# A change to a kernel

A Trainium2 kernel in raw Bass. Each change is traced through the code before it is run; then its result is given, and at the end why.

## The inputs

The reference program's inputs, by name, type and shape:

~~~text
x: float32 [1, 256, 512]
ctx_2048: float32 [1, 4096, 512]
L0_xattn_wq: float32 [512, 512]
L0_xattn_bq: float32 [512]
L0_xattn_wkv: float32 [1024, 512]
L0_xattn_bkv: float32 [1024]
L0_xattn_wp: float32 [512, 512]
L0_xattn_bp: float32 [512]
L0_attn_weight_qkv: float32 [3072, 512]
L0_attn_weight_proj: float32 [512, 2048]
L0_ffn_w_gate_up: float32 [4096, 512]
L0_ffn_w_down: float32 [512, 2048]
~~~

## The kernel

This version passes the check below. Parts that the changes do not touch are left out, as marked.

~~~python
from contextlib import ExitStack
import numpy as np
import concourse.bass as bass
from concourse import mybir
F32 = mybir.dt.float32
F32R = mybir.dt.float32r
BF16 = mybir.dt.bfloat16
ALU = mybir.AluOpType
ACT = mybir.ActivationFunctionType
AX = mybir.AxisListType
P = 128
N = 256
NT = N // P
D = 512
KT = D // P
M = 4096
H = 16
DH = D // H
HPG = P // DH
SPLIT_ROWS = 3 * DH
SUM_CHUNKS = (0, 1, 2, 4, 5, 6)
NSUMS = len(SUM_CHUNKS) - 1
SUMS_BEFORE = (-2, -1, 0, None, 1, 1, 2, None)
MAX_ROWS = 2
MT = M // P
CHUNKS = MT // 4
CW = 4 * N
XSCALE = float(DH) ** -0.5
NKV = 4
QPG = 4
HD = 128
SSCALE = float(HD) ** -0.5
MASKED = -3.0e38
BLOCKS = NT * (NT + 1) // 2
MAGIC = 12582912.0
QMAX = 127.0
QMIN_SCALE = 1e-8
EPS = 1e-5
CTX0 = 2
NCTX = M // D
SK = CTX0 + NCTX
SV = SK + 1
SQ0 = SK + 2
FF0 = SQ0 + 2 * NKV
FF_UNITS = 4
NSTREAM = FF0 + 3 * FF_UNITS
class Order:
    def __init__(self, eng, sem):
        self.eng, self.sem, self.base, self.n, self.start = eng, sem, 0, 0, 0
    def step(self, instruction):
        instruction.then_inc(self.sem, 1)
        self.n += 1
        self.eng.wait_ge(self.sem, self.base + self.n)
    def enter(self, done_before, i, steps):
        self.base, self.n, self.steps = done_before + i * steps, 0, steps
    def leave(self, done_before, iterations):
        assert self.n == self.steps, (self.n, self.steps)
        self.base, self.n = done_before + iterations * self.steps, 0
def positive(value):
    return not isinstance(value, int) or value > 0
def wait(eng, sem, value):
    if positive(value):
        eng.wait_ge(sem, value)
def perceiver(nc, x_in, stream, wq_in, wp_in, bias_cols, bias_rows, out):
    with ExitStack() as ctx:
        def sem(name):
            return ctx.enter_context(nc.semaphore(name))
        def sb(name, shape, dt, scope=None):
            return (scope or ctx).enter_context(nc.sbuf_tensor(name, shape, dt))
        kh_dram = nc.dram_tensor("kh_scratch", [D, M], F32, kind="Internal").ap()
        kl_dram = nc.dram_tensor("kl_scratch", [D, M], F32, kind="Internal").ap()
        qh_dram = nc.dram_tensor("qh_scratch", [D, N], F32, kind="Internal").ap()
        ql_dram = nc.dram_tensor("ql_scratch", [D, N], F32, kind="Internal").ap()
        f_ring = [sb(f"f_ring{i}", [P, KT, D], F32) for i in range(2)]
        h_ring = [sb(f"h_ring{i}", [P, KT, D], F32R) for i in range(2)]
        l_ring = [sb(f"l_ring{i}", [P, KT, D], F32R) for i in range(2)]
        x_cur = sb("x_cur", [P, NT, D], F32)
        x_hat = sb("x_hat", [P, NT, D], F32)
        o_all = sb("o_all", [P, NT, D], F32)
        biases = sb("biases", [P, 2 * KT], F32)
        bv_row = sb("bv_row", [P, D], F32)
        swp_row = sb("swp_row", [P, D], F32)
        wp_t = sb("wp_t", [P, KT, D], BF16)
        ident = sb("ident", [P, P], F32)
# ... lines 85 to 92 left out
        tok_s = sb("tok_s", [P, NT], F32)
# ... lines 94 to 108 left out
                wq_t = sb("wq_t", [P, KT, D], BF16, prep)
                ones = sb("ones", [P, P], F32, prep)
                diag = sb("diag", [P, KT, P], F32, prep)
                sx_row = sb("sx_row", [P, N], F32, prep)
                in_q = sb("in_q", [P, NT, D], BF16, prep)
                in_t = sb("in_t", [P, KT, N], BF16, prep)
                w_amax = sb("w_amax", [P, KT], F32, prep)
                w_inv = sb("w_inv", [P, KT], F32, prep)
                wq_s = sb("wq_s", [P, KT], F32, prep)
# ... lines 118 to 167 left out
        ps = ctx.enter_context(nc.psum_tensor("ps", [P, 8, 512], F32))
        def bank(i):
            return ps[:, i, :]
        wkv_raw = v_all[:].rearrange("p h m d -> p (h m d)")[:, 0:2 * KT * D].rearrange(
            "p (w k n) -> p w k n", w=2, k=KT)
# ... lines 173 to 176 left out
        f_loaded = [sem(f"f_loaded{i}") for i in range(3)]
        h_ready, l_ready = sem("h_ready"), sem("l_ready")
        piece_loaded = [sem(f"piece_loaded{kt}") for kt in range(KT)]
        piece_h, piece_l, wv_loaded = sem("piece_h"), sem("piece_l"), sem("wv_loaded")
        x_loaded, rows_loaded, w_loaded = sem("x_loaded"), sem("rows_loaded"), [sem("w_loaded0"), sem("w_loaded1")]
        biases_loaded = sem("biases_loaded")
        w_used = sem("w_used")
        consts_ready = sem("consts_ready")
# ... lines 185 to 187 left out
        quant_ready, tr_done, tr_evac = sem("quant_ready"), sem("tr_done"), sem("tr_evac")
        diag_ready, row_done, row_evac = sem("diag_ready"), sem("row_done"), sem("row_evac")
# ... lines 190 to 219 left out
        def slot(s):
            return s % 2 if s < FF0 else (s - FF0 + 2) % 3
        def uses(s):
            return sum(slot(r) == slot(s) for r in range(CTX0 + 1, s + 1))
        def load(sp, s, which):
            sp.dma_start(f_ring[which][:], stream[s]).then_inc(f_loaded[which], 16)
        def high(act, s, which, loads):
            act.wait_ge(f_loaded[which], 16 * loads)
            nc.scalar.copy(h_ring[which][:], f_ring[which][:]).then_inc(h_ready, 1)
        def low(dve, s, which):
            dve.wait_ge(h_ready, s + 1)
            nc.vector.tensor_tensor(l_ring[which][:], f_ring[which][:], h_ring[which][:].bitcast(F32),
                                    ALU.subtract).then_inc(l_ready, 1)
        def seen_keys(st):
            return slice(st * P, st * P + (st + 1) * P)
        def key_bank(c, g):
            return bank(g if isinstance(c, int) and c == 0 else g % 2)
        def value_bank(c, mt):
            return bank((4 if isinstance(c, int) and c == 0 else 2) + mt % 2)
        def first_pieces(kt):
            return ((wkv_raw[:, 0, kt, :], wkv_h[0][:, kt, :], wkv_l[0][:, kt, :]),
                    (f_ring[0][:, kt, :], h_ring[0][:, kt, :], l_ring[0][:, kt, :]))
        def wait_piece(eng, kt, piece, chunk, n):
            if kt < KT - 1:
                eng.wait_ge(piece, 2 * kt + n)
            else:
                eng.wait_ge(chunk, n)
        def three_pass(out_ap, lh, ll, rh, rl, start, stop):
            nc.tensor.matmul(out_ap, lh, rh, start=start, stop=False)
            nc.tensor.matmul(out_ap, lh, rl, start=False, stop=False)
            return nc.tensor.matmul(out_ap, ll, rh, start=False, stop=stop)
        def row_statistics(order, t):
            order.step(nc.vector.bn_stats(stats[:, t, :], x_cur[:, t, :]))
            order.step(nc.vector.bn_aggr(mean_var[:, t, :], stats[:, t, :]))
            nc.vector.tensor_scalar_add(var_eps[:, t:t + 1], mean_var[:, t, 1:2], EPS).then_inc(var_ready, 1)
        def normalize_rows(dve, nth):
            for t in range(NT):
                dve.wait_ge(rstd_ready, NT * nth + t + 1)
                nc.vector.tensor_scalar(x_hat[:, t, :], x_cur[:, t, :], mean_var[:, t, 0:1], rstd[:, t:t + 1],
                                        ALU.subtract, ALU.mult).then_inc(xhat_ready, 1)
        def quantize(order, values, biggest, scale, inverse, tiles):
            order.step(nc.vector.tensor_reduce(biggest, values, axis=AX.X, op=ALU.max,
                                               apply_absolute_value=True))
            scales(order, biggest, scale, inverse)
            for t in range(tiles):
                order.step(nc.vector.tensor_scalar(values[:, t, :], values[:, t, :], inverse[:, t:t + 1],
                                                   MAGIC, ALU.mult, ALU.add))
            order.step(nc.vector.tensor_scalar(values, values, MAGIC, QMAX, ALU.subtract, ALU.min))
        def scales(order, biggest, scale, inverse):
            order.step(nc.vector.tensor_scalar(scale, biggest, 1.0 / QMAX, QMIN_SCALE, ALU.mult, ALU.max))
            order.step(nc.vector.reciprocal(inverse, scale))
        def quantize_tokens(order, values, tok_q, heads_maxima=None):
            order.step(nc.vector.tensor_reduce(amax[:], values[:] if heads_maxima is None else heads_maxima[:],
                                               axis=AX.X, op=ALU.max, apply_absolute_value=True))
            scales(order, amax[:], tok_s[:], tok_inv[:])
            for t in range(NT):
                order.step(nc.vector.tensor_scalar(values[:, t, :], values[:, t, :], tok_inv[:, t:t + 1],
                                                   MAGIC, ALU.mult, ALU.add))
                order.step(nc.vector.tensor_scalar(values[:, t, :], values[:, t, :], MAGIC, QMAX,
                                                   ALU.subtract, ALU.min))
                nc.vector.tensor_scalar_max(tok_q[:, t, :], values[:, t, :], -QMAX).then_inc(quant_ready, 1)
        def transpose_tokens(t, tok_q):
            to = bank(4 + t).bitcast(BF16).rearrange("p (k n) -> p k n", n=P)
            for kt in range(KT):
                last = nc.tensor.transpose(to[:, kt, :], tok_q[:, t, kt * P:(kt + 1) * P], ident_b[:])
            return last
        def maximum_row_bank():
            return bank(5)[SPLIT_ROWS:SPLIT_ROWS + MAX_ROWS, 0:N]
        def merge_bank():
            return bank(5)
        def maximum_bank(j):
            return bank((6, 4, 6)[j] if j < 3 else 4 + j % 3)
        def is_last(g):
            return isinstance(g, int) and g == NKV - 1
        def is_last_unit(u):
            return isinstance(u, int) and u == FF_UNITS - 1
        def needs_third(u):
            return not isinstance(u, int) or u + 2 < FF_UNITS
        @block.sync
        def _(sp):
            for kt in range(KT):
                sp.dma_start(wkv_raw[:, 0, kt, :], stream[0][:, kt, :]).then_inc(piece_loaded[kt], 16)
                sp.dma_start(f_ring[0][:, kt, :], stream[CTX0][:, kt, :]).then_inc(piece_loaded[kt], 16)
            sp.dma_start(wkv_raw[:, 1], stream[1]).then_inc(wv_loaded, 16)
            load(sp, CTX0 + 1, 1)
            sp.wait_ge(l_ready, CTX0)
            load(sp, CTX0 + 2, 0)
            def load_wp(half):
                sp.wait_ge(w_used, half + 1)
                sp.dma_start((o_all, w_raw)[half][:], wp_in.rearrange("(o p) i -> p o i", p=P)[
                    :, 2 * half:2 * half + 2, :]).then_inc(w_loaded[half], 16)
            def store_q():
                for g in range(KT):
# ... lines 313 to 316 left out
            def load_q(to, done, h):
                for r, src in enumerate((qh_dram, qh_dram, ql_dram)):
                    sp.dma_start(to[r * DH:(r + 1) * DH, :].bitcast(F32), src[bass.ts(h, DH), :]).then_inc(done, 16)
# ... lines 320 to 329 left out
            def context_chunk(i, k):
                c = 2 * i + k
                last = isinstance(i, int) and c == NCTX - 1
                if k == 0 and not (isinstance(i, int) and i == 0):
                    load_k0(i - 1)
                for g in range(KT):
                    if k == 1 and g == 0 and not (isinstance(i, int) and i == 0):
                        sp.wait_ge(k0_loaded, 48 * i)
                    sp.wait_ge(kh_evac, 4 * c + g + 1)
                    sp.dma_start(kh_dram[g * P:(g + 1) * P, bass.ts(c, D)],
                                 kh_buf[:, g, :].bitcast(F32)).then_inc(k_stored[g], 16)
                    sp.wait_ge(kl_evac, 4 * c + g + 1)
                    sp.dma_start(kl_dram[g * P:(g + 1) * P, bass.ts(c, D)],
                                 kl_buf[:, g, :].bitcast(F32)).then_inc(k_stored[g], 16)
                    if isinstance(i, int) and c == 1 and g < 2:
                        load_wp(g)
                    if last and g == 0:
                        load_k0(NCTX // 2 - 1)
                    if g == 1:
                        sp.wait_ge(l_ready, c + 4)
                        load(sp, c + 5, 1 - k)
# ... lines 351 to 367 left out
            def load_v(p, h):
                sp.dma_start(v_head[p][:], v_all[:, h, :, :]).then_inc(vh_loaded[p], 16)
# ... lines 370 to 409 left out
        def _(pool):
            order = Order(pool, pool_order)
            def inverse_roots(nth):
                for t in range(NT):
                    pool.wait_ge(var_ready, NT * nth + t + 1)
                    nc.gpsimd.tensor_tensor(rstd[:, t:t + 1], var_eps[:, t:t + 1], minus_half[:, t:t + 1],
                                            ALU.pow).then_inc(rstd_ready, 1)
            order.step(nc.gpsimd.memset(minus_half[:], -0.5))
            for tile in (ident, ident_b):
                order.step(nc.gpsimd.memset(tile[:], 0.0))
            nc.gpsimd.memset(ones[:], 1.0).then_inc(consts_ready, 1)
            for tile in (ident, ident_b):
                nc.gpsimd.affine_select(out=tile[:], in_=tile[:], compare_op=ALU.not_equal, fill=1.0, base=0,
                                        pattern=[[-1, P]], channel_multiplier=1).then_inc(consts_ready, 1)
            nc.gpsimd.memset(ones_col[:], 1.0).then_inc(ones_set, 1)
            inverse_roots(0)
            pool.wait_ge(ql_ready, KT)
            pool.wait_ge(ones_set, 1)
            nc.gpsimd.memset(k_stack[0][SPLIT_ROWS:P, :].bitcast(F32), 1.0).then_inc(ones_set, 1)
            pool.wait_ge(k_done, KT * NCTX)
            pool.wait_ge(ones_set, 2)
            nc.gpsimd.memset(k_stack[1][SPLIT_ROWS:P, :].bitcast(F32), 1.0).then_inc(ones_set, 1)
            def sum_chunks(h, p):
                for n, c in enumerate(SUM_CHUNKS[1:]):
                    pool.wait_ge(exp_done, 8 * h + c + 1)
                    if n == 0:
                        wait(pool, sums_used, h - 1)
                    else:
                        pool.wait_ge(sums_done, NSUMS * h + n)
                    nc.gpsimd.tensor_tensor(p_sum[:, p, :], p_ring[:, 0, :] if n == 0 else p_sum[:, p, :],
                                            p_ring[:, c % 4, :], ALU.add).then_inc(sums_done, 1)
            for g in range(KT):
                pool.wait_ge(k_stored[g], 32 * NCTX)
            for h in range(2):
                sum_chunks(h, h)
            with pool.Fori(1, H // 2 - 1) as i:
                sum_chunks(2 * i, 0)
                sum_chunks(2 * i + 1, 1)
            sum_chunks(H - 2, 0)
            pool.wait_ge(o_done, NT * H)
            order.step(nc.gpsimd.memset(mask[:], 0.0))
            nc.gpsimd.affine_select(out=mask[:], in_=mask[:], compare_op=ALU.is_ge, fill=MASKED, base=0,
                                    pattern=[[-1, P]], channel_multiplier=1).then_inc(mask_ready, 1)
            inverse_roots(1)
            pool.wait_ge(linl_ready, 4)
            def copy_group(g):
                wait(pool, av_done, 4 * g)
                nc.gpsimd.tensor_copy(vg_h[:], vs_h[:, :, bass.ts(g, HD)].bitcast(F32)).then_inc(vg_ready, 1)
                nc.gpsimd.tensor_copy(vg_l[:], vs_l[:, :, bass.ts(g, HD)].bitcast(F32)).then_inc(vg_ready, 1)
            def low_part(s, w):
                pool.wait_ge(h_ready, s + 1)
                nc.gpsimd.tensor_tensor(l_ring[w][:], f_ring[w][:], h_ring[w][:].bitcast(F32),
                                        ALU.subtract).then_inc(l_ready, 1)
            copy_group(0)
            with pool.Fori(0, NKV - 1) as g:
                low_part(2 * g + SQ0 + 2, 0)
                copy_group(g + 1)
                low_part(2 * g + SQ0 + 3, 1)
            low_part(FF0, 2)
            inverse_roots(2)
        @block.scalar
        def _(act):
            for kt in range(KT):
                act.wait_ge(piece_loaded[kt], 32)
                for raw, h, _ in first_pieces(kt):
                    nc.scalar.copy(h, raw).then_inc(piece_h if kt < KT - 1 else h_ready, 1)
                if kt == 0:
                    act.dma_start(biases[:], bias_cols).then_inc(biases_loaded, 16)
                    act.dma_start(x_cur[:], x_in.rearrange("(t p) d -> p t d", p=P)).then_inc(x_loaded, 16)
            for half in range(2):
                act.dma_start((o_all, w_raw)[half][:], wq_in.rearrange("(o p) i -> p o i", p=P)[
                    :, 2 * half:2 * half + 2, :]).then_inc(w_loaded[half], 16)
            act.dma_start(bv_row[:], bias_rows[:, 0:D]).then_inc(rows_loaded, 16)
            act.dma_start(bp_row[:], bias_rows[:, D:2 * D]).then_inc(rows_loaded, 16)
            act.wait_ge(biases_loaded, 16)
            def evacuate_tokens(transposed_before, tok_t):
                for t in range(NT):
                    act.wait_ge(tr_done, transposed_before + t + 1)
                    nc.scalar.copy(tok_t[:, :, t * P:(t + 1) * P], bank(4 + t).bitcast(BF16).rearrange(
                        "p (k n) -> p k n", n=P)[:, 0:KT, :]).then_inc(tr_evac, 1)
            def evacuate_transposed(count, banks, to):
                act.wait_ge(tr_done, count)
                for i, b in enumerate(banks):
                    per = KT // len(banks)
                    nc.scalar.copy(to[:, per * i:per * (i + 1), :].rearrange("p k n -> p (k n)"),
                                   bank(b).bitcast(BF16)).then_inc(tr_evac, 1)
            def context_chunk(i, k):
                c = 2 * i + k
                first, second = (isinstance(i, int) and c == n for n in range(2))
                if not first:
                    act.wait_ge(v_done, 4 * c)
                    high(act, c + 3, 1 - k, i + 1)
                if first:
                    act.wait_ge(wv_loaded, 16)
                    nc.scalar.copy(wkv_h[1][:], wkv_raw[:, 1]).then_inc(h_ready, 1)
                for g in range(KT):
                    act.wait_ge(k_done, 4 * c + g + 1)
                    wait(act, k_stored[g], 32 * c)
                    nc.scalar.activation(kh_buf[:, g, :], key_bank(c, g), ACT.Identity,
                                         bias=biases[:, KT + g:KT + g + 1]).then_inc(kh_evac, 1)
                if first:
                    high(act, CTX0 + 1, 1, 1)
                if second:
                    evacuate_tokens(0, in_t)
                    evacuate_transposed(3, (5, 6), wq_t)
                for mt in range(4):
                    if second and mt == 3:
                        evacuate_transposed(4, (7, 4), wp_t)
                    act.wait_ge(v_done, 4 * c + mt + 1)
                    nc.scalar.copy(v_all[:, :, 4 * c + mt, :],
                                   value_bank(c, mt).rearrange("p (h d) -> p h d", d=DH)).then_inc(v_evac, 1)
                if second:
                    act.wait_ge(row_done, 1)
                    nc.scalar.copy(swp_row[:], bank(5)).then_inc(row_evac, 1)
                    act.wait_ge(row_done, 2)
                    nc.scalar.copy(sx_row[:], bank(6)[:, 0:N]).then_inc(row_evac, 1)
            context_chunk(0, 0)
            context_chunk(0, 1)
            with act.Fori(1, NCTX // 2) as i:
                context_chunk(i, 0)
                context_chunk(i, 1)
            def evacuate_output(h):
                act.wait_ge(sums_used, h + 1)
                nc.scalar.copy(o_t[:], bank(7)).then_inc(ot_evac, 1)
            def maximum_row(h, p):
                act.wait_ge(mrow_done, h + 1)
                nc.scalar.copy(q_stack[p][SPLIT_ROWS:SPLIT_ROWS + MAX_ROWS, :], maximum_row_bank()).then_inc(mrow_ready, 1)
            def exponentials(h, first=False):
                for c in range(CHUNKS):
                    if c == 2 and not first:
# ... lines 540 to 564 left out
            def flat(ap):
                return ap.rearrange("p a n -> p (a n)")
# ... lines 567 to 575 left out
            def scaled_query(u):
                nc.scalar.activation(flat(qt_h[:, 2 * u:2 * u + 2, :]), bank(4 + u), ACT.Copy,
                                     scale=SSCALE).then_inc(linh_ready, 1)
# ... lines 579 to 599 left out
                def output_high(j):
                    act.wait_ge(av_done, 4 * g + j + 1)
                    nc.scalar.copy(ot_h[:, j, :], bank(3)[:, 0:N]).then_inc(oth_ready, 1)
# ... lines 603 to 662 left out
            def silu(u, v):
                act.wait_ge(gu_done, 4 * u + 2 * v + 1)
                wait(act, hid_ready, 2 * u + v - 1)
                nc.scalar.activation(gate[:, v, :], bank(v), ACT.Silu).then_inc(gate_ready, 1)
# ... lines 667 to 693 left out
        def _(dve):
            order = Order(dve, dve_order)
            for kt in range(KT):
                for n, (raw, h, l) in enumerate(first_pieces(kt)):
                    wait_piece(dve, kt, piece_h, h_ready, n + 1)
                    nc.vector.tensor_tensor(l, raw, h.bitcast(F32), ALU.subtract).then_inc(
                        piece_l if kt < KT - 1 else l_ready, 1)
            dve.wait_ge(biases_loaded, 16)
            def quantize_weight_half(nth, scales):
                half = nth % 2
                raw = (o_all, w_raw)[half]
                dve.wait_ge(w_loaded[half], 16 * (nth // 2 + 1))
                quantize(order, raw[:], w_amax[:, 0:2], scales[:, 2 * half:2 * half + 2], w_inv[:, 0:2], 2)
                nc.vector.tensor_scalar_max(w_q[nth // 2][:, 2 * half:2 * half + 2, :], raw[:], -QMAX).then_inc(w_used, 1)
                dve.wait_ge(w_used, nth + 1)
            def weight_and_token_rows():
                dve.wait_ge(consts_ready, 3)
                for o in range(KT):
                    nc.vector.tensor_scalar(diag[:, o, :], ident[:], wp_s[:, o:o + 1], None,
                                            ALU.mult).then_inc(diag_ready, 1)
                dve.wait_ge(row_done, 1)
                for t in range(NT):
                    nc.vector.tensor_scalar(diag[:, t, :], ident[:], tok_s[:, t:t + 1], None,
                                            ALU.mult).then_inc(diag_ready, 1)
            def split_queries():
                dve.wait_ge(row_evac, 2)
                for g in range(KT):
                    dve.wait_ge(q_done, g // 2 + 1)
                    at = slice((g % 2) * N, (g % 2 + 1) * N)
                    order.step(nc.vector.scalar_tensor_tensor(
                        out=q_f, in0=bank(7 if g < 2 else 4)[:, at], scalar=wq_s[:, g:g + 1], in1=sx_row[:],
                        op0=ALU.mult, op1=ALU.mult))
                    nc.vector.tensor_scalar(qh_buf[:, g, :].bitcast(F32R), q_f, biases[:, g:g + 1], None,
                                            ALU.add).then_inc(qh_ready, 1)
                    dve.wait_ge(qh_ready, g + 1)
                    nc.vector.scalar_tensor_tensor(out=ql_buf[:, g, :].bitcast(F32R), in0=q_f, scalar=biases[:, g:g + 1],
                                                   in1=qh_buf[:, g, :], op0=ALU.add,
                                                   op1=ALU.subtract).then_inc(ql_ready, 1)
                    dve.wait_ge(ql_ready, g + 1)
            def k_low(c, g):
                dve.wait_ge(kh_evac, 4 * c + g + 1)
                nc.vector.scalar_tensor_tensor(out=kl_buf[:, g, :], in0=key_bank(c, g),
                                               scalar=biases[:, KT + g:KT + g + 1],
                                               in1=kh_buf[:, g, :].bitcast(F32), op0=ALU.add,
                                               op1=ALU.subtract).then_inc(kl_evac, 1)
            dve.wait_ge(h_ready, CTX0 + 1)
            nc.vector.tensor_tensor(wkv_l[1][:], wkv_raw[:, 1], wkv_h[1][:].bitcast(F32),
                                    ALU.subtract).then_inc(l_ready, 1)
            for g in range(KT):
                k_low(0, g)
            dve.wait_ge(x_loaded, 16)
            for t in range(NT):
                row_statistics(order, t)
            normalize_rows(dve, 0)
            dve.wait_ge(xhat_ready, NT)
            low(dve, CTX0 + 1, 1)
            quantize_tokens(order, x_hat, in_q)
            quantize_weight_half(0, wq_s)
            k_low(1, 0)
            low(dve, CTX0 + 2, 0)
            k_low(1, 1)
            quantize_weight_half(1, wq_s)
            k_low(1, 2)
            k_low(1, 3)
            for nth in (2, 3):
                quantize_weight_half(nth, wp_s)
            dve.wait_ge(rows_loaded, 32)
            for t in range(NT):
                order.step(nc.vector.tensor_tensor(x_cur[:, t, :], x_cur[:, t, :], bp_row[:], ALU.add))
            weight_and_token_rows()
            split_queries()
            def first_maxima(first, last, mc0=0):
                for j in range(first, last):
                    dve.wait_ge(max_done, 2 * mc0 + j + 1)
                    nc.vector.reduce_max(m_part[:, mc0 + j // NT, j % NT:j % NT + 1], bank(4 + j % 2),
                                         AX.X).then_inc(max_read, 1)
# ... lines 770 to 774 left out
            def context_chunk(i, k):
                c = 2 * i + k
                for g in range(KT):
                    k_low(c, g)
                    if g == 1:
                        low(dve, c + 3, 1 - k)
                if k == 0:
                    first_maxima(0, 4, 2 * i - 2)
# ... lines 783 to 808 left out
            def output_maximum(part, first, last):
                dve.wait_ge(o_done, NT * last)
                order.step(nc.vector.tensor_reduce(a_part[:, :, part], o_all[:, :, first * DH:last * DH], axis=AX.X,
                                                   op=ALU.max, apply_absolute_value=True))
# ... lines 813 to 855 left out
            def flat(ap):
                return ap.rearrange("p a n -> p (a n)")
            def low_of(to, whole, high_part, done):
                nc.vector.tensor_tensor(to, whole, high_part.bitcast(F32), ALU.subtract).then_inc(done, 1)
# ... lines 860 to 889 left out
            def invert(j, g):
                dve.wait_ge(pe_ready, 8 * g + 2 * j + 2)
                wait(dve, pn_ready, 8 * g + 2 * j - 2)
                nc.vector.reciprocal(s_inv[:, j % 2, :], s_sum[:, j % 2, :]).then_inc(inv_ready, 1)
            def group(g):
                first, more = isinstance(g, int) and g == 0, not is_last(g)
                def transposed_low(j):
                    dve.wait_ge(pth_ready, 4 * g + j + 1)
                    low_of(pt_l[:, j % 2, :], bank(2)[:, 0:BLOCKS * P], pt_h[:, j % 2, :], ptl_ready)
                def output_low(j):
                    dve.wait_ge(oth_ready, 4 * g + j + 1)
                    low_of(ot_l[:, j, :], bank(3)[:, 0:N], ot_h[:, j, :], otl_ready)
                def next_query(u):
                    dve.wait_ge(linh_ready, 2 * g + 7 + u)
                    scaled_query_low(u)
# ... lines 905 to 976 left out
        def _(pe):
            def at128(t):
                return slice(t * P, (t + 1) * P)
            def keep_busy(count, to):
                for _ in range(count):
                    nc.tensor.matmul(bank(to)[:, 0:P], ident[:], ident[:], start=True, stop=True)
            def split_chunk(s):
                pe.wait_ge(h_ready, s + 1)
                pe.wait_ge(l_ready, s + 1)
            def transpose_weights(which, banks):
                for kt in range(KT):
                    to = bank(banks[kt // 2]).bitcast(BF16)
                    for ot in range(KT):
                        last = nc.tensor.transpose(to[:, (kt % 2) * D + ot * P:(kt % 2) * D + (ot + 1) * P],
                                                   w_q[which][:, ot, at128(kt)], ident_b[:])
                return last
            def prepare_queries():
                pe.wait_ge(consts_ready, 3)
                for t in range(NT):
                    pe.wait_ge(quant_ready, t + 1)
                    transpose_tokens(t, in_q).then_inc(tr_done, 1)
                pe.wait_ge(w_used, 2)
                pe.wait_ge(tr_evac, NT)
                transpose_weights(0, (5, 6)).then_inc(tr_done, 1)
            def transpose_wp():
                pe.wait_ge(w_used, 4)
                pe.wait_ge(tr_evac, 4)
                transpose_weights(1, (7, 4)).then_inc(tr_done, 1)
            def project_queries():
                pe.wait_ge(diag_ready, KT)
                nc.tensor.matmul(bank(5), ones[:], diag[:].rearrange("p a n -> p (a n)"), start=True,
                                 stop=True).then_inc(row_done, 1)
                pe.wait_ge(diag_ready, KT + NT)
                nc.tensor.matmul(bank(6)[:, 0:N], ones[:], diag[:, 0:NT, :].rearrange("p a n -> p (a n)"),
                                 start=True, stop=True).then_inc(row_done, 1)
                pe.wait_ge(tr_evac, 6)
                for g in range(KT):
                    to = bank(7 if g < 2 else 4)[:, (g % 2) * N:(g % 2 + 1) * N]
                    for kt in range(KT):
                        last = nc.tensor.matmul(to, wq_t[:, kt, at128(g)], in_t[:, kt, :], start=kt == 0,
                                                stop=kt == KT - 1)
                    if g % 2 == 1:
                        last.then_inc(q_done, 1)
            def first_maximum_tile(j, k_at, read):
                wait(pe, max_read, read)
                nc.tensor.matmul(bank(4 + j % 2), q_max[0][0:SPLIT_ROWS, at128(j % NT)],
                                 k_stack[0][0:SPLIT_ROWS, k_at], start=True, stop=True).then_inc(max_done, 1)
            def maxima(h, p, loads, first, last):
                for j in range(first, last):
# ... lines 1026 to 1037 left out
                    nc.tensor.matmul(maximum_bank(j), q_max[p][0:SPLIT_ROWS, at128(j % NT)],
                                     k_stack[p][0:SPLIT_ROWS, j // NT * D:(j // NT + 1) * D],
                                     start=True, stop=True).then_inc(max_done, 1)
            def context_chunk(i, k):
                c = 2 * i + k
                first, second, last_one = (isinstance(i, int) and c == n for n in (0, 1, NCTX - 1))
                if not first:
                    split_chunk(c + CTX0)
                def key_block(g, kt):
                    return three_pass(key_bank(c, g), wkv_h[0][:, kt, at128(g)], wkv_l[0][:, kt, at128(g)],
                                      h_ring[k][:, kt, :], l_ring[k][:, kt, :], kt == 0, kt == KT - 1)
                if first:
                    for kt in range(KT):
                        wait_piece(pe, kt, piece_h, h_ready, 2)
                        wait_piece(pe, kt, piece_l, l_ready, 2)
                        for g in range(KT):
                            last = key_block(g, kt)
                            if kt == KT - 1:
                                last.then_inc(k_done, 1)
                else:
                    for g in range(KT):
                        wait(pe, kl_evac, 4 * c + g - 1)
                        for kt in range(KT):
                            last = key_block(g, kt)
                        last.then_inc(k_done, 1)
                if first:
                    split_chunk(CTX0)
                if second:
                    pe.wait_ge(v_evac, 4)
                    prepare_queries()
                for mt in range(4):
                    if second and mt == 3:
                        transpose_wp()
                    wait(pe, v_evac, 4 * c + mt - 1)
                    for kt in range(KT):
                        last = three_pass(value_bank(c, mt), h_ring[k][:, kt, at128(mt)], l_ring[k][:, kt, at128(mt)],
                                          wkv_h[1][:, kt, :], wkv_l[1][:, kt, :], kt == 0, kt == KT - 1)
                    last.then_inc(v_done, 1)
                    if k == 0 and not first:
                        if mt == 0:
                            pe.wait_ge(qm_loaded[0], 48)
                            pe.wait_ge(k0_loaded, 48 * i)
                            pe.wait_ge(ql_ready, KT)
                        first_maximum_tile(mt, bass.ts(2 * i - 2 + mt // NT, D), 0 if mt < 2 else 4 * i - 5 + mt)
                    if last_one and mt in (1, 2):
                        pe.wait_ge(k0_loaded, 48 * 4)
                        for j in (10 + 2 * mt, 11 + 2 * mt):
                            first_maximum_tile(j, slice(j // NT * D, (j // NT + 1) * D), j - 1)
                    if last_one and mt == 3:
                        maxima(1, 1, 1, 0, 2)
                if k == 1 and not second:
                    pe.wait_ge(max_read, 4 * i)
                if second:
                    project_queries()
            pe.wait_ge(consts_ready, 3)
            keep_busy(10, 7)
            context_chunk(0, 0)
            context_chunk(0, 1)
            with nc.tensor.Fori(1, NCTX // 2 - 1) as i:
# ... lines 1097 to 1139 left out
            def summed_denominators(h, p):
                pe.wait_ge(sums_done, NSUMS * h + NSUMS)
                denominators(p_sum[:, p, :]).then_inc(sums_used, 1)
# ... lines 1143 to 1149 left out
                def next_maxima(start, end):
                    maxima(h + 1, 1 - p, next_loads, start, end)
                def score(c):
                    scores(h, p, loads, c)
                def value(c):
                    values(h, p, loads, c)
# ... lines 1156 to 1307 left out
                def projection(t, j, w, stop=False):
                    return three_pass(bank(6 + t), ot_h[:, j, at128(t)], ot_l[:, j, at128(t)], h_ring[w][:, j, :],
                                      l_ring[w][:, j, :], first and j == 0, stop)
# ... lines 1311 to 1390 left out
def kernel(**inputs):
    import concourse.bacc as bacc
    from concourse.bass_utils import run_bass_kernel_spmd
    def array(name):
        return np.asarray(inputs[name])
    def packed(weight_t):
        return weight_t.reshape(KT, P, D).transpose(1, 0, 2)
# ... lines 1398 to 1403 left out
    def of_groups(first):
        return packed(np.concatenate([qkv[g * group_rows + first:g * group_rows + first + HD]
                                      for g in range(NKV)]).T)
    def gate_and_up(w):
        return packed(np.concatenate([gate_up[w * 2 * P:(w + 1) * 2 * P],
                                      gate_up[FF_UNITS * D + w * 2 * P:FF_UNITS * D + (w + 1) * 2 * P]]).T)
# ... lines 1410 to 1422 left out
    arrays = {
# ... lines 1424 to 1428 left out
        "bias_rows": np.tile(np.concatenate([bkv[D:], array("L0_xattn_bp")]), (P, 1)),
# ... lines 1430 to 1432 left out
    args = [nc.dram_tensor(name, a.shape, mybir.dt.from_np(a.dtype), kind="ExternalInput").ap()
            for name, a in arrays.items()]
    out = nc.dram_tensor("out", (N, D), F32, kind="ExternalOutput").ap()
# ... lines 1436 to 1439 left out
~~~

## The check

Each version is built for the chip and then run in the instruction-level simulator with its race detector on. The run must end, and the outputs must be finite and agree with the reference within bounds. A version can fail by a data race, a semaphore race, a deadlock, NaN or inf, wrong values, a read of memory that it has not written, or a refusal by the build. The simulator fills memory that was never written with NaN and refuses most reads of bytes that still belong to an earlier tile.

## Change 1, to the kernel above

~~~diff
--- before.py
+++ after.py
@@ -177,7 +177,9 @@
         f_loaded = [sem(f"f_loaded{i}") for i in range(3)]
         h_ready, l_ready = sem("h_ready"), sem("l_ready")
         piece_loaded = [sem(f"piece_loaded{kt}") for kt in range(KT)]
-        piece_h, piece_l, wv_loaded = sem("piece_h"), sem("piece_l"), sem("wv_loaded")
+        piece_wh, piece_h, piece_l = sem("piece_wh"), sem("piece_h"), sem("piece_l")
+        wv_loaded = [sem("wv_loaded0"), sem("wv_loaded1")]
+        half_h, half_l = sem("half_h"), sem("half_l")
         x_loaded, rows_loaded, w_loaded = sem("x_loaded"), sem("rows_loaded"), [sem("w_loaded0"), sem("w_loaded1")]
         biases_loaded = sem("biases_loaded")
         w_used = sem("w_used")
@@ -236,14 +238,13 @@
             return bank(g if isinstance(c, int) and c == 0 else g % 2)
         def value_bank(c, mt):
             return bank((4 if isinstance(c, int) and c == 0 else 2) + mt % 2)
-        def first_pieces(kt):
-            return ((wkv_raw[:, 0, kt, :], wkv_h[0][:, kt, :], wkv_l[0][:, kt, :]),
-                    (f_ring[0][:, kt, :], h_ring[0][:, kt, :], l_ring[0][:, kt, :]))
         def wait_piece(eng, kt, piece, chunk, n):
             if kt < KT - 1:
-                eng.wait_ge(piece, 2 * kt + n)
+                eng.wait_ge(piece, n * (kt + 1))
             else:
-                eng.wait_ge(chunk, n)
+                eng.wait_ge(chunk, 2)
+        def half_of(w, half):
+            return w[:, 2 * half:2 * half + 2, :]
         def three_pass(out_ap, lh, ll, rh, rl, start, stop):
             nc.tensor.matmul(out_ap, lh, rh, start=start, stop=False)
             nc.tensor.matmul(out_ap, lh, rl, start=False, stop=False)
@@ -257,13 +258,15 @@
                 dve.wait_ge(rstd_ready, NT * nth + t + 1)
                 nc.vector.tensor_scalar(x_hat[:, t, :], x_cur[:, t, :], mean_var[:, t, 0:1], rstd[:, t:t + 1],
                                         ALU.subtract, ALU.mult).then_inc(xhat_ready, 1)
-        def quantize(order, values, biggest, scale, inverse, tiles):
+        def quantize(order, values, biggest, scale, inverse, tiles, between=None):
             order.step(nc.vector.tensor_reduce(biggest, values, axis=AX.X, op=ALU.max,
                                                apply_absolute_value=True))
             scales(order, biggest, scale, inverse)
             for t in range(tiles):
                 order.step(nc.vector.tensor_scalar(values[:, t, :], values[:, t, :], inverse[:, t:t + 1],
                                                    MAGIC, ALU.mult, ALU.add))
+            if between is not None:
+                between()
             order.step(nc.vector.tensor_scalar(values, values, MAGIC, QMAX, ALU.subtract, ALU.min))
         def scales(order, biggest, scale, inverse):
             order.step(nc.vector.tensor_scalar(scale, biggest, 1.0 / QMAX, QMIN_SCALE, ALU.mult, ALU.max))
@@ -278,8 +281,11 @@
                 order.step(nc.vector.tensor_scalar(values[:, t, :], values[:, t, :], MAGIC, QMAX,
                                                    ALU.subtract, ALU.min))
                 nc.vector.tensor_scalar_max(tok_q[:, t, :], values[:, t, :], -QMAX).then_inc(quant_ready, 1)
+        def token_bank(t, together):
+            at = bank(4 if together else 4 + t).bitcast(BF16).rearrange("p (k n) -> p k n", n=P)
+            return at[:, KT * t:KT * (t + 1), :] if together else at[:, 0:KT, :]
         def transpose_tokens(t, tok_q):
-            to = bank(4 + t).bitcast(BF16).rearrange("p (k n) -> p k n", n=P)
+            to = token_bank(t, tok_q is in_q)
             for kt in range(KT):
                 last = nc.tensor.transpose(to[:, kt, :], tok_q[:, t, kt * P:(kt + 1) * P], ident_b[:])
             return last
@@ -300,7 +306,8 @@
             for kt in range(KT):
                 sp.dma_start(wkv_raw[:, 0, kt, :], stream[0][:, kt, :]).then_inc(piece_loaded[kt], 16)
                 sp.dma_start(f_ring[0][:, kt, :], stream[CTX0][:, kt, :]).then_inc(piece_loaded[kt], 16)
-            sp.dma_start(wkv_raw[:, 1], stream[1]).then_inc(wv_loaded, 16)
+            for half in range(2):
+                sp.dma_start(half_of(wkv_raw[:, 1], half), half_of(stream[1], half)).then_inc(wv_loaded[half], 16)
             load(sp, CTX0 + 1, 1)
             sp.wait_ge(l_ready, CTX0)
             load(sp, CTX0 + 2, 0)
@@ -471,22 +478,27 @@
         def _(act):
             for kt in range(KT):
                 act.wait_ge(piece_loaded[kt], 32)
-                for raw, h, _ in first_pieces(kt):
-                    nc.scalar.copy(h, raw).then_inc(piece_h if kt < KT - 1 else h_ready, 1)
-                if kt == 0:
-                    act.dma_start(biases[:], bias_cols).then_inc(biases_loaded, 16)
-                    act.dma_start(x_cur[:], x_in.rearrange("(t p) d -> p t d", p=P)).then_inc(x_loaded, 16)
+                to_h = nc.scalar.copy(h_ring[0][:, kt, :], f_ring[0][:, kt, :])
+                if kt < KT - 1:
+                    to_h.then_inc(piece_h, 1)
+                else:
+                    to_h.then_inc(h_ready, 2)
+            act.dma_start(biases[:], bias_cols).then_inc(biases_loaded, 16)
+            act.dma_start(x_cur[:], x_in.rearrange("(t p) d -> p t d", p=P)).then_inc(x_loaded, 16)
             for half in range(2):
                 act.dma_start((o_all, w_raw)[half][:], wq_in.rearrange("(o p) i -> p o i", p=P)[
                     :, 2 * half:2 * half + 2, :]).then_inc(w_loaded[half], 16)
             act.dma_start(bv_row[:], bias_rows[:, 0:D]).then_inc(rows_loaded, 16)
             act.dma_start(bp_row[:], bias_rows[:, D:2 * D]).then_inc(rows_loaded, 16)
+            for half in range(2):
+                act.wait_ge(wv_loaded[half], 16)
+                nc.scalar.copy(half_of(wkv_h[1], half), half_of(wkv_raw[:, 1], half)).then_inc(
+                    h_ready if half else half_h, 1)
             act.wait_ge(biases_loaded, 16)
             def evacuate_tokens(transposed_before, tok_t):
                 for t in range(NT):
                     act.wait_ge(tr_done, transposed_before + t + 1)
-                    nc.scalar.copy(tok_t[:, :, t * P:(t + 1) * P], bank(4 + t).bitcast(BF16).rearrange(
-                        "p (k n) -> p k n", n=P)[:, 0:KT, :]).then_inc(tr_evac, 1)
+                    nc.scalar.copy(tok_t[:, :, t * P:(t + 1) * P], token_bank(t, tok_t is in_t)).then_inc(tr_evac, 1)
             def evacuate_transposed(count, banks, to):
                 act.wait_ge(tr_done, count)
                 for i, b in enumerate(banks):
@@ -499,9 +511,6 @@
                 if not first:
                     act.wait_ge(v_done, 4 * c)
                     high(act, c + 3, 1 - k, i + 1)
-                if first:
-                    act.wait_ge(wv_loaded, 16)
-                    nc.scalar.copy(wkv_h[1][:], wkv_raw[:, 1]).then_inc(h_ready, 1)
                 for g in range(KT):
                     act.wait_ge(k_done, 4 * c + g + 1)
                     wait(act, k_stored[g], 32 * c)
@@ -510,19 +519,19 @@
                 if first:
                     high(act, CTX0 + 1, 1, 1)
                 if second:
+                    act.wait_ge(row_done, 1)
+                    nc.scalar.copy(sx_row[:], bank(5)[:, 0:N]).then_inc(row_evac, 1)
                     evacuate_tokens(0, in_t)
-                    evacuate_transposed(3, (5, 6), wq_t)
+                    evacuate_transposed(3, (6, 7), wq_t)
                 for mt in range(4):
                     if second and mt == 3:
-                        evacuate_transposed(4, (7, 4), wp_t)
+                        evacuate_transposed(4, (4, 5), wp_t)
                     act.wait_ge(v_done, 4 * c + mt + 1)
                     nc.scalar.copy(v_all[:, :, 4 * c + mt, :],
                                    value_bank(c, mt).rearrange("p (h d) -> p h d", d=DH)).then_inc(v_evac, 1)
                 if second:
-                    act.wait_ge(row_done, 1)
-                    nc.scalar.copy(swp_row[:], bank(5)).then_inc(row_evac, 1)
                     act.wait_ge(row_done, 2)
-                    nc.scalar.copy(sx_row[:], bank(6)[:, 0:N]).then_inc(row_evac, 1)
+                    nc.scalar.copy(swp_row[:], bank(6)).then_inc(row_evac, 1)
             context_chunk(0, 0)
             context_chunk(0, 1)
             with act.Fori(1, NCTX // 2) as i:
@@ -694,26 +703,36 @@
         def _(dve):
             order = Order(dve, dve_order)
             for kt in range(KT):
-                for n, (raw, h, l) in enumerate(first_pieces(kt)):
-                    wait_piece(dve, kt, piece_h, h_ready, n + 1)
-                    nc.vector.tensor_tensor(l, raw, h.bitcast(F32), ALU.subtract).then_inc(
-                        piece_l if kt < KT - 1 else l_ready, 1)
+                dve.wait_ge(piece_loaded[kt], 32)
+                nc.vector.tensor_copy(wkv_h[0][:, kt, :], wkv_raw[:, 0, kt, :]).then_inc(piece_wh, 1)
+                dve.wait_ge(piece_wh, kt + 1)
+                nc.vector.tensor_tensor(wkv_l[0][:, kt, :], wkv_raw[:, 0, kt, :], wkv_h[0][:, kt, :].bitcast(F32),
+                                        ALU.subtract).then_inc(piece_l if kt < KT - 1 else l_ready, 1)
+                wait_piece(dve, kt, piece_h, h_ready, 1)
+                nc.vector.tensor_tensor(l_ring[0][:, kt, :], f_ring[0][:, kt, :], h_ring[0][:, kt, :].bitcast(F32),
+                                        ALU.subtract).then_inc(piece_l if kt < KT - 1 else l_ready, 1)
+            for half in range(2):
+                dve.wait_ge(h_ready if half else half_h, CTX0 + 1 if half else 1)
+                nc.vector.tensor_tensor(half_of(wkv_l[1], half), half_of(wkv_raw[:, 1], half),
+                                        half_of(wkv_h[1], half).bitcast(F32),
+                                        ALU.subtract).then_inc(l_ready if half else half_l, 1)
             dve.wait_ge(biases_loaded, 16)
-            def quantize_weight_half(nth, scales):
+            def quantize_weight_half(nth, scales, between=None):
                 half = nth % 2
                 raw = (o_all, w_raw)[half]
                 dve.wait_ge(w_loaded[half], 16 * (nth // 2 + 1))
-                quantize(order, raw[:], w_amax[:, 0:2], scales[:, 2 * half:2 * half + 2], w_inv[:, 0:2], 2)
+                quantize(order, raw[:], w_amax[:, 0:2], scales[:, 2 * half:2 * half + 2], w_inv[:, 0:2], 2, between)
                 nc.vector.tensor_scalar_max(w_q[nth // 2][:, 2 * half:2 * half + 2, :], raw[:], -QMAX).then_inc(w_used, 1)
                 dve.wait_ge(w_used, nth + 1)
-            def weight_and_token_rows():
+            def token_row():
                 dve.wait_ge(consts_ready, 3)
+                for t in range(NT):
+                    nc.vector.tensor_scalar(diag[:, t, :], ident[:], tok_s[:, t:t + 1], None,
+                                            ALU.mult).then_inc(diag_ready, 1)
+            def weight_row():
+                dve.wait_ge(row_done, 1)
                 for o in range(KT):
                     nc.vector.tensor_scalar(diag[:, o, :], ident[:], wp_s[:, o:o + 1], None,
-                                            ALU.mult).then_inc(diag_ready, 1)
-                dve.wait_ge(row_done, 1)
-                for t in range(NT):
-                    nc.vector.tensor_scalar(diag[:, t, :], ident[:], tok_s[:, t:t + 1], None,
                                             ALU.mult).then_inc(diag_ready, 1)
             def split_queries():
                 dve.wait_ge(row_evac, 2)
@@ -736,9 +755,6 @@
                                                scalar=biases[:, KT + g:KT + g + 1],
                                                in1=kh_buf[:, g, :].bitcast(F32), op0=ALU.add,
                                                op1=ALU.subtract).then_inc(kl_evac, 1)
-            dve.wait_ge(h_ready, CTX0 + 1)
-            nc.vector.tensor_tensor(wkv_l[1][:], wkv_raw[:, 1], wkv_h[1][:].bitcast(F32),
-                                    ALU.subtract).then_inc(l_ready, 1)
             for g in range(KT):
                 k_low(0, g)
             dve.wait_ge(x_loaded, 16)
@@ -748,19 +764,18 @@
             dve.wait_ge(xhat_ready, NT)
             low(dve, CTX0 + 1, 1)
             quantize_tokens(order, x_hat, in_q)
-            quantize_weight_half(0, wq_s)
-            k_low(1, 0)
+            quantize_weight_half(0, wq_s, between=lambda: k_low(1, 0))
+            token_row()
+            k_low(1, 1)
             low(dve, CTX0 + 2, 0)
-            k_low(1, 1)
-            quantize_weight_half(1, wq_s)
-            k_low(1, 2)
+            quantize_weight_half(1, wq_s, between=lambda: k_low(1, 2))
             k_low(1, 3)
             for nth in (2, 3):
                 quantize_weight_half(nth, wp_s)
             dve.wait_ge(rows_loaded, 32)
             for t in range(NT):
                 order.step(nc.vector.tensor_tensor(x_cur[:, t, :], x_cur[:, t, :], bp_row[:], ALU.add))
-            weight_and_token_rows()
+            weight_row()
             split_queries()
             def first_maxima(first, last, mc0=0):
                 for j in range(first, last):
@@ -991,26 +1006,26 @@
                                                    w_q[which][:, ot, at128(kt)], ident_b[:])
                 return last
             def prepare_queries():
-                pe.wait_ge(consts_ready, 3)
+                pe.wait_ge(diag_ready, NT)
+                nc.tensor.matmul(bank(5)[:, 0:N], ones[:], diag[:, 0:NT, :].rearrange("p a n -> p (a n)"),
+                                 start=True, stop=True).then_inc(row_done, 1)
                 for t in range(NT):
                     pe.wait_ge(quant_ready, t + 1)
                     transpose_tokens(t, in_q).then_inc(tr_done, 1)
                 pe.wait_ge(w_used, 2)
-                pe.wait_ge(tr_evac, NT)
-                transpose_weights(0, (5, 6)).then_inc(tr_done, 1)
+                transpose_weights(0, (6, 7)).then_inc(tr_done, 1)
             def transpose_wp():
                 pe.wait_ge(w_used, 4)
                 pe.wait_ge(tr_evac, 4)
-                transpose_weights(1, (7, 4)).then_inc(tr_done, 1)
+                pe.wait_ge(row_evac, 1)
+                transpose_weights(1, (4, 5)).then_inc(tr_done, 1)
             def project_queries():
-                pe.wait_ge(diag_ready, KT)
-                nc.tensor.matmul(bank(5), ones[:], diag[:].rearrange("p a n -> p (a n)"), start=True,
+                pe.wait_ge(diag_ready, KT + NT)
+                nc.tensor.matmul(bank(6), ones[:], diag[:].rearrange("p a n -> p (a n)"), start=True,
                                  stop=True).then_inc(row_done, 1)
-                pe.wait_ge(diag_ready, KT + NT)
-                nc.tensor.matmul(bank(6)[:, 0:N], ones[:], diag[:, 0:NT, :].rearrange("p a n -> p (a n)"),
-                                 start=True, stop=True).then_inc(row_done, 1)
-                pe.wait_ge(tr_evac, 6)
                 for g in range(KT):
+                    if g == 2:
+                        pe.wait_ge(tr_evac, 6)
                     to = bank(7 if g < 2 else 4)[:, (g % 2) * N:(g % 2 + 1) * N]
                     for kt in range(KT):
                         last = nc.tensor.matmul(to, wq_t[:, kt, at128(g)], in_t[:, kt, :], start=kt == 0,
@@ -1048,10 +1063,17 @@
                                       h_ring[k][:, kt, :], l_ring[k][:, kt, :], kt == 0, kt == KT - 1)
                 if first:
                     for kt in range(KT):
-                        wait_piece(pe, kt, piece_h, h_ready, 2)
+                        pe.wait_ge(piece_wh, kt + 1)
+                        wait_piece(pe, kt, piece_h, h_ready, 1)
+                        for g in range(KT):
+                            nc.tensor.matmul(key_bank(c, g), wkv_h[0][:, kt, at128(g)], h_ring[k][:, kt, :],
+                                             start=kt == 0, stop=False)
                         wait_piece(pe, kt, piece_l, l_ready, 2)
                         for g in range(KT):
-                            last = key_block(g, kt)
+                            nc.tensor.matmul(key_bank(c, g), wkv_l[0][:, kt, at128(g)], h_ring[k][:, kt, :],
+                                             start=False, stop=False)
+                            last = nc.tensor.matmul(key_bank(c, g), wkv_h[0][:, kt, at128(g)], l_ring[k][:, kt, :],
+                                                    start=False, stop=kt == KT - 1)
                             if kt == KT - 1:
                                 last.then_inc(k_done, 1)
                 else:
@@ -1061,7 +1083,8 @@
                             last = key_block(g, kt)
                         last.then_inc(k_done, 1)
                 if first:
-                    split_chunk(CTX0)
+                    pe.wait_ge(half_h, 1)
+                    pe.wait_ge(half_l, 1)
                 if second:
                     pe.wait_ge(v_evac, 4)
                     prepare_queries()
@@ -1070,6 +1093,8 @@
                         transpose_wp()
                     wait(pe, v_evac, 4 * c + mt - 1)
                     for kt in range(KT):
+                        if first and mt == 0 and kt == KT // 2:
+                            split_chunk(CTX0)
                         last = three_pass(value_bank(c, mt), h_ring[k][:, kt, at128(mt)], l_ring[k][:, kt, at128(mt)],
                                           wkv_h[1][:, kt, :], wkv_l[1][:, kt, :], kt == 0, kt == KT - 1)
                     last.then_inc(v_done, 1)
@@ -1090,7 +1115,7 @@
                 if second:
                     project_queries()
             pe.wait_ge(consts_ready, 3)
-            keep_busy(10, 7)
+            keep_busy(7, 7)
             context_chunk(0, 0)
             context_chunk(0, 1)
             with nc.tensor.Fori(1, NCTX // 2 - 1) as i:
~~~

### Trace

1. The hunks in diff order.
- Semaphores: adds `piece_wh`, `half_h`, `half_l`; `wv_loaded` becomes a pair.
- `first_pieces` goes, `wait_piece` counts change, `half_of` is new.
- `quantize` gains `between`.
- `token_bank` is new: for `in_q`/`in_t` both token tiles go to bank 4; otherwise bank 4+t.
- SP: the value weights load in two halves.
- ACT: copies only `f_ring[0]` pieces (last one adds 2 to `h_ready`), issues its DMAs, copies two halves of `wkv_h[1]`. In chunk 1 it evacuates `sx_row` from bank 5 first, `wq_t` from 6 and 7, `wp_t` from 4 and 5, `swp_row` from 6.
- DVE: makes `wkv_h[0]` and both low parts, the value halves, then `token_row` early and `weight_row` late, with `k_low` inside `quantize`.
- PE: token row first in bank 5, tokens in bank 4, `wq` in 6 and 7, `wp` in 4 and 5, weight row in 6; first key chunk split into high and low passes; value chunk waits per half; `keep_busy(7, 7)`.

2. First pieces. Does every counter reach its wait? DVE waits `piece_loaded[kt]` at 32, so both piece DMAs have landed, and copies with `.then_inc(piece_wh, 1)`: 1, 2, 3, 4. It waits `piece_wh, kt + 1` before its own subtract. ACT's `piece_h` runs 1, 2, 3, then `h_ready` goes to 2. DVE's `wait_piece(dve, kt, piece_h, h_ready, 1)` asks piece_h 1, 2, 3, then h_ready 2. `piece_l` gains two per trip: 2, 4, 6, then `l_ready` 2. PE asks `n * (kt + 1)` with n=2: 2, 4, 6, then l_ready 2. All agree. The Trainium skill's page on the overall guide says compute semaphores go by 1; `to_h.then_inc(h_ready, 2)` departs from that wording. Whether the builder refuses a 2 is not shown, so it stays a residual risk, not a finding.

3. Accumulation in the first key chunk. Key banks for c=0 are 0 to 3, one group each. `start=kt == 0` occurs only on the high-high matmul; `stop=kt == KT - 1` on the last. The three products equal those of `three_pass`. `k_done` rises at kt=3, g=0..3, and each bank has then had its last write, so ACT's read of bank g follows. Closed.

4. Value halves. ACT: `half_h` to 1, then h_ready to 3. DVE: waits half_h 1 and h_ready 3, giving half_l 1 and l_ready 3. PE waits half_h and half_l for kt=0, 1, then `split_chunk(CTX0)` (3 and 3) at kt=2. Does `v_all` overwrite `wkv_raw` early? The first evacuation waits `v_done` 1, which follows l_ready 3, after the last DVE read of `wkv_raw`. SP's reload of `f_ring[0]` waits `l_ready, CTX0`, i.e. 2, after the subtract of piece 3, which itself followed ACT's copy. Closed.

5. Deadlock in chunk 1. PE key blocks g=0..3 need kl_evac 3, 4, 5, 6. DVE order: `low(3)`, tokens, half 0 with `k_low(1, 0)` inside, `token_row`, `k_low(1, 1)`, `low(4)`, half 1 with `k_low(1, 2)`, `k_low(1, 3)`. k_low(1,0) needs kh_evac 5, from PE's g=0, which needs only kl_evac 3 and split_chunk(3). kl_evac 5 frees g=2; k_low(1,1) gives 6 and frees g=3. `low(4)` needs h_ready 5, which ACT gives after `v_done` 4. `token_row` waits only `consts_ready`, from Pool. PE then wants `diag_ready` 2, already given. ACT wants row_done 1 after its four key evacuations; PE gives it in `prepare_queries`. No cycle. `between` runs between two order steps, each of which has been waited, and `k_low` touches other buffers.

6. Bank reuse for the token row and weights. Bank 5 is written after `pe.wait_ge(v_evac, 4)`, so chunk 0's value reads of banks 4 and 5 are over. Bank 7 held only `keep_busy` writes of PE itself, and bank 6 none. `transpose_wp` into 4 and 5 waits tr_evac 4 (two tokens, two `wq` copies) and row_evac 1 (`sx_row` out of bank 5). The weight row in bank 6 and g<2 in bank 7 come after that tr_evac 4; g=2 in bank 4 waits tr_evac 6. `weight_row` rewrites `diag` after row_done 1. Closed.

7. Token transposes within bank 4. PE's loop:
`pe.wait_ge(quant_ready, t + 1)`
`transpose_tokens(t, in_q).then_inc(tr_done, 1)`
`token_bank(t, True)` is `bank(4)` as BF16, 8 blocks of 128: t=0 takes blocks 0 to 3 (bytes 0 to 1023), t=1 blocks 4 to 7 (bytes 1024 to 2047). Both lie in one 2 KiB bank on all 128 partitions.

ACT's loop: `act.wait_ge(tr_done, transposed_before + t + 1)` with transposed_before 0. At t=0 it passes at tr_done 1 and reads `token_bank(0, True)` in bank 4. Does anything hold PE's t=1 transposes until that read is over? PE's only wait there is `quant_ready, 2`. DVE reached 2 inside `quantize_tokens`, before `token_row`, so it was met before PE entered. PE proceeds at once to four transposes into bank 4, while ACT has been released to read bank 4. `tr_evac` is not waited until `transpose_wp`.

Could ACT be held elsewhere? Its previous instruction is the `sx_row` copy after row_done 1; that may delay it on some timings but orders nothing between ACT's read and PE's write. Disjoint bytes do not help: the Trainium skill's PSUM page states that a TensorE write and a ScalarE read in the same bank and quadrant at once raise `PSUM_COLLISION`, disjoint columns included, and that the hardware does not arbitrate. Before the change t=1 went to bank 5, so the pair was in different banks. This pair is an unordered bank conflict.

8. The remaining pairs. ACT's t=1 read waits tr_done 2, after the last token transpose into bank 4; PE's next writes go to 6 and 7, and its next write to bank 4 waits tr_evac 4. The `sx_row` read of bank 5 runs beside writes to bank 4 only. The `wq` evacuation waits tr_done 3, after both banks are written; during it PE writes banks 2 and 3. The `wp` evacuation waits tr_done 4. These are clean. The left-out lines of `exponentials`, `group` and `unit` are not needed for this.

9. Weighing. Semaphore counts, buffer reuse and progress hold. The increment of 2 is a small chance of a refusal. The fault followed to its end is step 7: ACT reads the first half of bank 4 on tr_done 1 while PE writes the second half with no wait between. The forecast is a data race reported as a PSUM bank conflict in chunk 1.

Verdict before the run: it fails with a data race (chance of passing: 10 in 100).

### Result

The version failed with a data race.

~~~text
PsumBankConflict: PSUM bank conflict (core 0): Activation READ(ps) and the earlier PE WRITE(ps) both use PSUM bank 4, partitions 0-31, and nothing orders them: the earlier instruction is PE instruction #160 and engine Activation is only synchronized with PE instructions through #156.
Prior Instruction I-2759 :  PE Matmult out=[dt.bfloat16@ps_set+4992:[[8192, 128], [1, 128]]] in=[dt.bfloat16@ident_b_set:[[128, 128], [1, 128]], dt.bfloat16@in_q_set+896:[[1024, 128], [1, 128]]] start_tensor_calc=True stop_tensor_calc=True is_transpose=True tile_size=(128, 128) tile_position=(0, 0)  update:S[tr_done]++1
Current Instruction I-826 : ACT TensorCopy wait:S[tr_done]>=1 out=[dt.bfloat16@in_t_set:[[1024, 128], [256, 4], [1, 128]]] in=[dt.bfloat16@ps_set+4096:[[8192, 128], [1, 512]]]  update:S[tr_evac]++1
~~~

## Trying a fix

Step 7 found this fault: PE #160 is the last `in_q` transpose of t=1, in bank 4, while ACT's wait at `tr_done` 1 reaches only #156, the last of t=0. ACT's first read must count both tiles; PE needs no new wait.

~~~diff
--- before.py
+++ after.py
@@ -498,5 +498,5 @@
             def evacuate_tokens(transposed_before, tok_t):
                 for t in range(NT):
-                    act.wait_ge(tr_done, transposed_before + t + 1)
+                    act.wait_ge(tr_done, transposed_before + (NT if tok_t is in_t else t + 1))
                     nc.scalar.copy(tok_t[:, :, t * P:(t + 1) * P], token_bank(t, tok_t is in_t)).then_inc(tr_evac, 1)
             def evacuate_transposed(count, banks, to):
~~~

For `in_t`, ACT now reads bank 4 only after `tr_done` 2, when PE's last token transpose is complete. PE's next write there waits for `tr_evac` 4. No cycle arises, because PE's second tile needs only `quant_ready` 2. The counts stay the same, and other callers keep their wait on separate banks. A later conflict that this one hid, in the moved rows or in left-out users of the buffers, is the remaining risk, judged small. Chance of passing: 88 in 100.

The patched version passed the check.

The run confirms that waiting for both tiles closes the bank 4 conflict, and no hidden fault showed; the patched version was not run on a chip. It cures the fault and keeps the shared bank, giving up the overlap of ACT's first copy with PE's second tile. "ACT's first read must count both tiles" is too strong: a wait by PE for `tr_evac` 1 before the second tile would order the pair too. The other callers of `evacuate_tokens` are in left-out lines, so what the try says of them rests on the printed helpers and on the pass.

## Why change 1 failed

The deciding rule is on the Trainium skill's PSUM page: two engines' accesses to one bank and quadrant need ordering, disjoint columns included. Before the change, `bank(4 + t)` kept the second tile in another bank. That page also says that an increment on the matmul itself fires on completion, so the longer wait is a cure. A chip would be harmed if the two overlap: `PSUM_COLLISION` and mostly wrong data for the reader (not run).

The trace in hindsight. The forecast was right, and step 7 decided it. One sentence of step 8 is false: the `sx_row` read of bank 5 need not run beside writes to bank 4 only. After the token tiles PE writes banks 6 and 7 and the first two value tiles in banks 2 and 3 without a wait that needs that read to be over, so those writes may run beside it too; none is in bank 5, so the pair is still clean. Recounted, the semaphore values of steps 2 and 4 and the byte ranges of step 7 hold. Step 2 left open whether `to_h.then_inc(h_ready, 2)` would be refused; the failing version reached the race detector, and the patched version leaves that line alone and passed, so the check accepts it. Its behaviour on a chip was not run. Steps 5 and 6, on progress and bank reuse, agree with that pass.

To carry over. When a change packs tiles that had separate PSUM banks into one bank and quadrant, check that each access there by one engine is ordered, one way or the other, against each access there by another engine, because disjoint columns of one bank and quadrant still collide.
